# A change to a kernel

A Trainium2 kernel in raw Bass. Each change is traced through the code before it is run; then its result is given, and at the end why.

## The inputs

From the reference program:

~~~python
kernel_name = 'mk_xattn_ffn_d1_seqx_r4_10a197'
~~~

The reference program's inputs, by name, type and shape:

~~~text
x: float32 [16, 112, 256]
ctx_1024: float32 [16, 375, 256]
L0_xattn_w_sim: float32 [768]
L0_xattn_b_sim: float32 [1]
L0_xattn_W_qv: float32 [1024, 256]
L0_xattn_b_qv: float32 [256]
L0_ffn_ln1_w: float32 [4, 256]
L0_ffn_ln2_w: float32 [4, 256]
L0_ffn_wq: float32 [4, 256, 1024]
L0_ffn_wk: float32 [4, 256, 256]
L0_ffn_wv: float32 [4, 256, 256]
L0_ffn_wo: float32 [4, 1024, 256]
L0_ffn_wr: float32 [4, 256, 8]
L0_ffn_wg: float32 [4, 8, 256, 512]
L0_ffn_wu: float32 [4, 8, 256, 512]
L0_ffn_wd: float32 [4, 8, 512, 256]
~~~

## The kernel

This version passes the check below. Parts that the changes do not touch are left out, as marked.

~~~python
from contextlib import ExitStack
import concourse.bass as bass
from concourse import mybir
ALU = mybir.AluOpType
ACT = mybir.ActivationFunctionType
AX_X = mybir.AxisListType.X
F32 = mybir.dt.float32
BF16 = mybir.dt.bfloat16
U32 = mybir.dt.uint32
I32 = mybir.dt.int32
B, S, D = 16, 112, 256
CTX = 375
CR = 125
CB = CTX // CR
L, NH, NKV, HD = 4, 16, 4, 64
FF, E, TOPK = 512, 8, 2
# ... lines 17 to 20 left out
NP = B // PB
TN = PB * S
LEAD = 5
# ... lines 24 to 26 left out
PARTS = ((0, 9), (9, 12), (12, 16))
NPART = len(PARTS)
PN = max(z - a for a, z in PARTS)
WHOLE = -(-(PARTS[0][1] * S * TOPK - E * (SLOT - 1)) // SLOT)
NT = B * S * TOPK // SLOT + E - 1
TILES = ((NT + 1) // 2, NT // 2)
FIRST = PARTS[0][1] * S * TOPK // SLOT + E
FIRST2 = PARTS[1][1] * S * TOPK // SLOT + E
IN_TURN = 8
NK = NT - E
MA = PARTS[0][1] * S // SLOT
MORE = [-(-(z - PARTS[0][1]) * S // SLOT) for a, z in PARTS]
HROWS = NT * SLOT
assert NT % 2 == 1 and WHOLE % 2 == 0
DX = D + 4
EPS = 1e-05
# ... lines 43 to 48 stand in the diff
KP = KB * PAD
BLOCKS = [(i, j) for i in range(QB) for j in range(i + 1)]
C_ID, C_H = 0, 128
C_COS = C_H + PN
C_HEAD = C_COS
C_SIN = C_COS + S
C_LOW = C_SIN + S
C_ONE = C_LOW + S
C_E = C_ONE + 128
C_M = C_E + E
C_T = C_M + MA
C_ROWS = C_T + NK
C_CAUSAL = C_ROWS + 2 * S
C_G = C_CAUSAL + 2 * S
C_TRI = C_G + E
C_END = C_TRI + E * E
# ... lines 65 to 95 left out
        self.engine, self.sem, self.base, self.n = engine, sem, base, 0
# ... lines 97 to 100 left out
def xattn_ffn(nc, x, ctx_1024, w_sim, b_sim, W_qv, b_qv, ln1_w, ln2_w, wq, wk, wv, wo, wr, wg, wu, wd, const, out):
    with ExitStack() as stack:
# ... lines 103 to 157 left out
        prob = parena[:, :].rearrange("q (n k) -> q n k", n=NH)
# ... lines 159 to 213 left out
        rsum = sb("rsum", [S, 2, NH])
        rrec = sb("rrec", [S, NH])
# ... lines 216 to 221 left out
        ps = stack.enter_context(nc.psum_tensor("ps", [128, 8, 512], F32))
# ... lines 223 to 243 left out
        p_v, p_qk, p_sc, p_ot, p_wo, p_t2, p_lg, p_t1, p_rt = (sem(n) for n in (
            "p_v", "p_qk", "p_sc", "p_ot", "p_wo", "p_t2", "p_lg", "p_t1", "p_rt"))
        a_v, a_exp, a_ot, a_sq1, a_xn1, a_t1, a_sq2, a_t2, a_rt = (sem(n) for n in (
            "a_v", "a_exp", "a_ot", "a_sq1", "a_xn1", "a_t1", "a_sq2", "a_t2", "a_rt"))
        d_rope, d_max, d_sum, d_turn, d_wo, d_lg, d_x, d_yr, d_oh, d_rt, d_pos, d_te, d_out, d_gate = (sem(n) for n in (
            "d_rope", "d_max", "d_sum", "d_turn", "d_wo", "d_lg", "d_x", "d_yr", "d_oh", "d_rt", "d_pos", "d_te", "d_out", "d_gate"))
        m_tx, m_g, m_u, m_th, m_dn, moe_done = (sem(n) for n in ("m_tx", "m_g", "m_u", "m_th", "m_dn", "moe_done"))
# ... lines 251 to 262 left out
        def bc(ap, axis, shape):
            return ap.unsqueeze(axis).to_broadcast(shape)
# ... lines 265 to 280 left out
        def _(sp):
# ... lines 282 to 326 left out
            def regroup(l, b):
                sp.wait_ge(d_turn, l * 32 + 2 * b + 2)
                sp.wait_ge(p_ot, l * 32 + 2 * b)
# ... lines 330 to 439 left out
        def _(pool):
# ... lines 441 to 455 left out
            def row_factors(b, out):
                pool.wait_ge(var_ready[out], b + 1)
                eps(norm_factors(rstd[out][:, b:b + 1], moments[out][:, b, 1:2], GB))
                pool.tensor_scalar(shift[out][:, b:b + 1], moments[out][:, b, 0:1], rstd[out][:, b:b + 1], -1.0,
                                   ALU.mult, ALU.mult).then_inc(factors_ready[out], 1)
            def product(b):
# ... lines 462 to 464 left out
                pool.tensor_tensor(ehT[:, b % 4, :, :], encT[:, b % 8, :, :], hqT[:, b % 4, :, :], ALU.mult).then_inc(eh_ready, 1)
# ... lines 466 to 469 left out
            def arrange_weights(n, a0=0, a1=4 * KD):
# ... lines 471 to 473 left out
                for piece in range(a0, a1):
# ... lines 475 to 481 left out
                    last = pool.tensor_scalar(dst, src, -SCALE, None, ALU.mult)
# ... lines 483 to 508 left out
            def rows_in(l, b):
                pool.wait_ge(gathered[b % 2], (l - 1) * (16 * TOPK * B // 2) + (b // 2 + 1) * 16 * TOPK)
                row = x_sb[:, b, 0:D]
                for k in range(TOPK):
                    y = y_in[:, b % 2, k, :]
                    eps(pool.tensor_scalar(y, y, wts[:, b, k:k + 1], None, ALU.mult))
                    ins = pool.tensor_tensor(row, row, y, ALU.add)
                    if k == 0:
                        eps(ins)
                ins.then_inc(d_yr, 1)
                pool.wait_ge(d_yr, l * B + b + 1)
                pool.tensor_scalar(row, row, CLIP, -CLIP, ALU.min, ALU.max).then_inc(d_x, 1)
            def attention(l):
                for b in range(B):
                    g, odd = b // 2, b % 2
                    more = g + 1 < NP
                    if l and b + LEAD + 1 < B:
                        if b + LEAD + 1 == PARTS[0][1]:
                            stored(l, NT)
                        gather(l, b + LEAD + 1)
                    if odd and g + 2 < NP:
                        in_factors(l, g + 2)
                    if odd and more:
# ... lines 532 to 541 stand in the diff
                        scatter_first(l, 0, PARTS[0][1])
            def scatter_row(h, b, k):
                pool.indirect_dma_start(
                    out=sorted_x if h == 0 else sorted_x[0:HROWS - WHOLE * SLOT, :],
                    out_offset=bass.IndirectOffsetOnAxis(ap=pos_x[:, b, k:k + 1], axis=0),
                    in_=x_sb[:, b, :], in_offset=None).then_inc(scattered[min(h, 1)], 16)
            def scatter(h, b):
                for k in range(TOPK):
                    scatter_row(h, b, k)
            def scatter_first(l, a, z):
                if a == 0:
                    pool.wait_ge(d_pos, l * NPART + 1)
                    alone(pool)
                for b in range(a, z):
                    scatter(0, b)
            def move_rows(l):
# ... lines 558 to 628 left out
        def _(pe):
# ... lines 630 to 717 left out
            def scores(l, b, p):
# ... lines 719 to 721 left out
                pe.wait_ge(g_rope, l * 32 + g * 4 + 2 * p + 2)
                def out(j):
                    return ps[0:S, score_bank(b, p) + j, 0:GN].rearrange("q (h k) -> q h k", h=4)
                for part, k0, k1 in ((0, 0, 64), (1, 64, S)):
                    for j in range(2):
                        js = slice(64 * j, 64 * j + 64)
                        pe.matmul(out(j)[:, :, k0:k1], causal_b[js, part, :], bc(rows_b[js, part, k0:k1], 1, [64, 4, k1 - k0]),
                                  start=(part == 0), stop=False)
                for i in range(4):
                    for j in range(2):
                        js = slice(64 * j, 64 * j + 64)
                        last = pe.matmul(out(j)[:, i, :], qT[g % 2][js, 4 * p + i, u * S:u * S + S],
                                         keys[g % 2][js, p, u * S:u * S + S], start=False, stop=(i == 3))
                last.then_inc(p_sc, 1)
            def layer(l, last_layer):
# ... lines 737 to 749 stand in the diff
                                out = ps[64 * j:64 * j + 64, weigh_bank(b, p), 0:GN].rearrange("d (h q) -> d h q", h=4)
                                if q0 == 0:
                                    out = out[:, :, 0:96].rearrange("d h (i q) -> d i h q", i=3)
                                    moved = probT[0:S, 0:3, 4 * unit:4 * unit + 4, :]
                                else:
                                    out, moved = out[:, :, 96:S], probT[0:S, 3, 4 * unit:4 * unit + 4, 0:S - 96]
                                last = pe.matmul(out, v_s[:, b % 4, unit * HD:unit * HD + HD], moved, start=True, stop=True)
                        last.then_inc(p_ot, 1)
                def turn_x(b):
                    bank, c = turned_at(b)
                    pe.wait_ge(d_wo, l * B + b + 1)
                    for k in range(KD):
                        last = pe.transpose(ps[:, bank, c + k * S:c + k * S + S],
                                            x_sb[:, b, 0:D].rearrange("p (m k) -> p k m", k=KD)[:, k], ident[0:S, 0:S])
                    last.then_inc(p_t2, 1)
                def route_logits(b):
                    bank, c = logits_at(b)
                    pe.wait_ge(a_t2, l * B + b + 1)
                    if b:
                        pe.wait_ge(d_lg, l * B + b)
                    for k in range(KD):
# ... lines 771 to 783 stand in the diff
                    N = (PARTS[h][1] - PARTS[h][0]) * TOPK
                    out_w = (N + 1) * E
                    hot = oh_b[h][:, :, :].rearrange("p a e -> p (a e)")
                    pe.matmul(ps[0:S, bank, RANKS:RANKS + out_w], ones_b[:, :], hot[:, 0:out_w], start=True, stop=False)
                    for n in range(2, N + 1):
                        pe.matmul(ps[0:S, bank, RANKS + n * E:RANKS + out_w], ones_b[:, :], hot[:, E:E + out_w - n * E],
                                  start=False, stop=False)
                    pe.matmul(ps[0:S, bank, RANKS:RANKS + out_w], low_b[:, :], hot[:, E:E + out_w], start=False, stop=True).then_inc(p_rt, 1)
                wr_l = wr_s[:, bass.ds(l, 1), :, :].rearrange("p a k e -> p (a k) e")
                def turn_tile(T, u, n, bank=5, at=0):
                    if isinstance(T, int) and WHOLE <= T < WHOLE + 2:
                        pe.wait_ge(ld_late[u], (l + 1) * 16)
                    else:
                        late_one = 0 if isinstance(T, int) and T < WHOLE else 1
                        pe.wait_ge(ld_xe[u], (l * (TILES[u] - 1) - late_one) * 16 + n * 16)
# ... lines 799 to 854 left out
                    if 0 <= m < LOADS:
                        heads_of(n, 0, m, 7)
                def iteration(b):
                    g, odd = b // 2, b % 2
                    more = g + 1 < NP
                    if b:
                        pe.wait_ge(a_exp, l * 32 + (2 if b == 1 else 2 * b - 1))
                        scores(l, b, 0)
                        if b > 1:
                            pe.wait_ge(a_exp, l * 32 + 2 * b)
                        if b == RANK_STEP + 1:
                            pe.wait_ge(d_rt, l * NPART + 1)
                        if b == MID_STEP + 1:
                            pe.wait_ge(d_rt, l * NPART + 2)
                        scores(l, b, 1)
# ... lines 870 to 875 stand in the diff
                        pe.wait_ge(a_v, l * NP + g + 1)
                        heads_of(l, g + 1, 1, 5)
                    if more and odd:
                        pe.wait_ge(d_rope, l * 40 + (g + 1) * LOADS + 2)
                        heads_of(l, g + 1, 3, 5)
                        pe.wait_ge(d_rope, l * 40 + (g + 1) * LOADS + 3)
                        heads_of(l, g + 1, 4, 4)
# ... lines 883 to 889 stand in the diff
                        out_project(b - 2, 1)
                    if more and not odd:
                        pe.wait_ge(d_rope, l * 40 + (g + 1) * LOADS + 1)
                        heads_of(l, g + 1, 2, 4)
                    if more and odd:
                        pe.wait_ge(d_rope, l * 40 + (g + 1) * LOADS + 4)
                        values(l, g + 1, 5)
# ... lines 897 to 904 stand in the diff
                            norm_turn(l, g + 2, k, 4, k * TN)
                    if b == 1:
                        pe.wait_ge(moe_done, l + 1)
                    if b:
                        weigh(b - 1)
                    if b == RANK_STEP or b == MID_STEP:
                        pe.wait_ge(a_exp, l * 32 + 2 * b + 2)
                        count_rows(0 if b == RANK_STEP else 1, 3)
                def tile(T, u, n, early=False, end=False, count=False, routed=False):
                    e = expert_of(T)
                    pe.wait_ge(m_xT, l * NT + T + 1)
                    pe.wait_ge(m_h, l * NT + T - 1)
                    up(T, u, e, wg_s, 2 * u, m_g)
                    if routed:
                        turn_x(B - 1)
# ... lines 920 to 935 left out
                    if early and end:
                        pe.wait_ge(m_h, l * NT + NT - 1)
                        scores(l + 1, 0, 0)
                    if isinstance(T, int) and T <= EARLY:
                        down(T - 1, 1 - u, None, expert_of(T - 1))
                    elif not (isinstance(T, int) and T == EARLY + 1):
                        down(T - 2, u, n - 1 - u - EARLY // 2, expert_of(T - 2))
                def pair(i):
                    tile(i * 2, 0, i + 1)
                    tile(i * 2 + 1, 1, i + 2)
                for b in range(B):
                    iteration(b)
                pe.wait_ge(ld_mw, (l + 1) * 16 * 3 * E)
                pe.wait_ge(d_te, l * 2 + 1)
                e0, e1 = expert_of(0), expert_of(1)
# ... lines 951 to 959 stand in the diff
                weigh(B - 1)
# ... lines 961 to 967 stand in the diff
                    out_project(B - 1, p)
                down(0, 0, None, e0)
                tile(2, 0, 2, routed=True)
                tile(3, 1, 3, count=True)
                for i in range(2, WHOLE // 2):
                    pair(i)
                pe.wait_ge(d_te, l * 2 + 2)
                alone(pe)
                pair(WHOLE // 2)
                with pe.Fori(WHOLE // 2 + 1, AHEAD // 2) as i:
                    pair(i)
                for T in range(AHEAD, NT):
                    tile(T, T % 2, (T + 1) // 2 + 1, early=not last_layer, end=(T == NT - 1))
                turn_hidden(NT - 1)
                down(NT - 2, 1, HID, expert_of(NT - 2))
# ... lines 983 to 1032 left out
        def _(act):
# ... lines 1034 to 1091 left out
                scale = ln1T[:, l, k:k + 1] if isinstance(l, int) else ln1T[:, bass.ds(l, 1), k]
                act.activation(xnT[:, g % 2, k, :], ps[:, bank, at:at + TN], ACT.Copy, scale=scale).then_inc(a_t1, 1)
            def copy_values(l, g, bank):
                act.wait_ge(p_v, l * NP + g + 1)
                c = g % 2 * 2
                act.activation(v_s[:, c:c + 2, :], ps[0:S, bank, :].rearrange("p (u n) -> p u n", u=2), ACT.Copy).then_inc(a_v, 1)
            def exponents(l, b, p, n0=0, n1=8):
                act.wait_ge(d_max, l * 32 + 2 * b + p + 1)
                for n in range(8 * p + n0, 8 * p + n1):
                    bank, h = n // 4 + score_bank(b, p) - 2 * p, n % 4
                    last = act.activation(prob[0:S, n, 0:S], ps[0:S, bank, h * S:h * S + S], ACT.Exp, bias=nmax[:, b % 2, n:n + 1], scale=-1.0, accum_out=rsum[:, b % 2, n:n + 1])
                if n1 == 8:
                    last.then_inc(a_exp, 1)
            def scale_probs(l, b):
                act.wait_ge(d_sum, l * B + b + 1)
                for n in range(8, NH):
# ... lines 1108 to 1115 stand in the diff
                    if b:
                        act.wait_ge(a_sq2, l * B + b)
                    act.activation(xsq[1], x_sb[:, b, 0:D], ACT.Square, scale=1.0 / 16,
                                   accum_out=ms2[:, b:b + 1]).then_inc(a_sq2, 1)
                def copy_out(b):
                    bank, c = turned_at(b)
                    act.wait_ge(p_t2, l * B + b + 1)
                    if b:
                        act.wait_ge(p_lg, l * B + b)
                    for k in range(KD):
                        last = act.activation(x2T[:, k, :], ps[:, bank, c + k * S:c + k * S + S], ACT.Copy,
                                              scale=ln2T[:, bass.ds(l, 1), k])
                    last.then_inc(a_t2, 1)
                def gate_exponents(h):
                    act.wait_ge(d_gate, l * NPART + h + 1)
                    n = PARTS[h][1] - PARTS[h][0]
# ... lines 1132 to 1142 left out
                    if not (isinstance(T, int) and T == 0):
                        act.wait_ge(m_h, l * NT + T)
                    act.activation(th, ps[:, 2 * u, :], ACT.Tanh, scale=er[:, u, 0:1]).then_inc(m_tanh, 1)
                def copy_hidden(T):
                    act.wait_ge(m_th, l * (EARLY + 1) + min(T, EARLY) + 1)
                    if T:
                        act.wait_ge(m_dn, l * NT + (T if T < EARLY else T - 1))
                    act.activation(hidT if T < EARLY else hidT_last, ps[:, 4, :].rearrange("p (c t) -> p c t", c=4),
                                   ACT.Copy).then_inc(m_hT, 1)
                def iteration(b):
                    g, odd = b // 2, b % 2
                    if b > 1:
                        copy_outputs(b - 2, 0)
                        copy_outputs(b - 2, 1)
                    if b + LEAD - 1 < B:
# ... lines 1158 to 1163 stand in the diff
                    if odd and g + 2 < NP:
                        norm_in(l, g + 2)
# ... lines 1166 to 1173 stand in the diff
                    if b == B - 1:
                        act.wait_ge(m_tx, l * NT + 2)
                        copy_tile(0, 0, 5)
                        copy_tile(1, 1, 5, KD * SLOT)
                    if b > 1:
                        square_out(b - 2)
                    if b == RANK_STEP + 1:
                        gate_exponents(0)
                    if b == MID_STEP + 1:
                        gate_exponents(1)
                def early(T, place):
                    n, at = l + 1, T - AHEAD
                    if place == 0:
                        if at == 2:
                            square_in(n, 1)
# ... lines 1189 to 1206 left out
                def tile(T, u, routed=False, ahead=False, end=False):
                    tanh(T, u)
                    if routed:
                        copy_out(B - 1)
                    if isinstance(T, int) and T <= EARLY:
                        copy_hidden(T - 1)
                    if routed:
                        square_out(B - 1)
                    if ahead:
                        early(T, 0)
                    if not end:
                        copy_tile(T + 1, 1 - u)
                    if ahead:
                        early(T, 1)
                for b in range(B):
                    iteration(b)
                copy_outputs(B - 2, 0)
# ... lines 1224 to 1229 stand in the diff
                copy_hidden(0)
                copy_out(B - 2)
                square_out(B - 2)
                copy_tile(2, 0)
                tile(2, 0, routed=True)
                tile(3, 1)
                gate_exponents(2)
                for T in range(4, EARLY + 2):
                    tile(T, T % 2)
                with act.Fori(EARLY // 2 + 1, AHEAD // 2) as i:
                    tile(i * 2, 0)
                    tile(i * 2 + 1, 1)
                for T in range(AHEAD, NT):
                    tile(T, T % 2, ahead=not last_layer, end=(T == NT - 1))
                copy_hidden(NT - 1)
# ... lines 1245 to 1304 left out
        def _(dve):
# ... lines 1306 to 1318 left out
            def row_max(b):
                dve.wait_ge(sim_done, b + 1)
                step(dve.tensor_reduce(row_top[:, b:b + 1], ps[0:S, 3, 0:CTX], AX_X, ALU.max))
                dve.tensor_scalar(row_neg[:, b:b + 1], row_top[:, b:b + 1], -1.0, None, ALU.mult).then_inc(max_ready, 1)
                dve.scalar_tensor_tensor(out=simmax[:, b:b + 1], in0=row_top[:, b:b + 1], scalar=bsim[:, :],
                                         in1=simrow[:, b:b + 1], op0=ALU.add, op1=ALU.add).then_inc(max_ready, 1)
            def scale_batt(m):
                dve.wait_ge(bt_exp, m + 1)
                step(dve.reciprocal(batt_rec[:, m:m + 1], batt_sum[:, m:m + 1]))
                dve.tensor_scalar(batt_row, batt_row, batt_rec[:, m:m + 1], None, ALU.mult).then_inc(bt_row, 1)
            def mix_weights(b):
# ... lines 1330 to 1335 left out
                for k in range(KD):
                    last = dve.scalar_tensor_tensor(out=wmix[:, b % 2, k, :], in0=wqv[:, 6 + k, :], scalar=hcT[:, b, k:k + 1],
                                                    in1=wqv[:, k, :], op0=ALU.mult, op1=ALU.add)
                last.then_inc(wm_ready, 1)
            def reciprocals(b):
                dve.wait_ge(exp_done, b + 1)
                dve.reciprocal(row_rec[:, b:b + 1], row_sum[:, b:b + 1]).then_inc(rec_ready, 1)
            def row_weights(b):
# ... lines 1344 to 1346 left out
                step(dve.scalar_tensor_tensor(out=scratch, in0=enc[:, b, :], scalar=1.0, in1=w1row, op0=ALU.mult, op1=ALU.mult,
                                              accum_out=simrow[:, b:b + 1]))
            def weigh_rows(b):
                dve.wait_ge(encT_ready, b + 1)
                for k in range(KD):
                    last = dve.tensor_scalar(e3T[:, k, :], encT[:, b % 8, k, :], wsT[:, 2, k:k + 1],
                                             wsT[:, 1, k:k + 1], ALU.mult, ALU.add)
                last.then_inc(e3_ready, 1)
            def batt_max(m):
# ... lines 1356 to 1359 left out
                dve.tensor_scalar(batt_neg[:, m:m + 1], batt_top[:, m:m + 1], -1.0, None, ALU.mult).then_inc(bt_top, 1)
# ... lines 1361 to 1366 left out
            def combine(step, l, b):
# ... lines 1368 to 1374 left out
                step(dve.scalar_tensor_tensor(out=row, in0=rows[0], scalar=wts[:, b, 0:1], in1=row, op0=ALU.mult, op1=ALU.add))
                dve.scalar_tensor_tensor(out=row, in0=rows[1], scalar=wts[:, b, 1:2], in1=row,
                                         op0=ALU.mult, op1=ALU.add).then_inc(d_yr, 1)
                dve.wait_ge(d_yr, l * B + b + 1)
            def rows_in(step, l, b):
                combine(step, l, b)
                dve.tensor_scalar(x_sb[:, b, 0:D], x_sb[:, b, 0:D], CLIP, -CLIP, ALU.min, ALU.max).then_inc(d_x, 1)
            def rotate(step, l, g, m, bank, between=None):
                dve.wait_ge(p_qk, l * 40 + g * LOADS + m + 1)
                out_c = k_flat[g % 2] if m == 0 else q_flat[g % 2][:, (m - 1) * GN:m * GN]
                def tokens(t):
                    return t.rearrange("p (b t) -> p b t", b=GB)
                if m == 0 and not (isinstance(l, int) and l == 0 and g == 0):
                    dve.wait_ge(g_rope, l * 32 + g * 4)
                if m == 2:
                    dve.wait_ge(d_rope, l * 40 + g * LOADS + 1)
                if m > 2:
                    dve.wait_ge(g_rope, l * 32 + g * 4 + m - 2)
                alone(dve)
                dve.stream_shuffle(rope[m % 2][:, :], ps[:, bank, 0:GN], [(i + 16) % 32 for i in range(32)]).then_inc(step.sem, 1)
                step.n += 1
                dve.tensor_tensor(tokens(out_c), tokens(ps[:, bank, 0:GN]), bc(cst[:, C_COS:C_COS + S], 1, [128, GB, S]), ALU.mult)
                dve.wait_ge(step.sem, step.base + step.n)
                ins = dve.tensor_tensor(tokens(rope[m % 2][:, :]), tokens(rope[m % 2][:, :]),
                                        bc(cst[:, C_SIN:C_SIN + S], 1, [128, GB, S]), ALU.mult)
                if m == 0:
                    if between and g > 1:
                        ins.then_inc(step.sem, 1)
                        step.n += 1
                        between(2 * g - 3)
                        dve.wait_ge(step.sem, step.base + step.n)
                    else:
                        step(ins)
                    ins = dve.tensor_tensor(out_c, out_c, rope[0][:, :], ALU.add)
                ins.then_inc(d_rope, 1)
            def maxima(step, l, b, p):
                dve.wait_ge(p_sc, l * 32 + 2 * b + p + 1)
                hs = slice(8 * p, 8 * p + 8)
                dve.tensor_reduce(nmax[:, b % 2, hs].rearrange("p (n h) -> p n h", n=2), heads(b, p), AX_X, ALU.min).then_inc(d_max, 1)
            def layer(l, last_layer):
                step = Steps(dve, dv, DVE_LEAD + (DVE_FIRST + (l - 1) * DVE_LAYER if l else 0))
# ... lines 1416 to 1426 stand in the diff
                    if b:
                        dve.wait_ge(ld_pt, (l * B + b - 1 + p) * 16 * len(BLOCKS))
                    elif l:
                        for u in range(2):
                            dve.wait_ge(st_ye[u], l * 16 * TILES[u] + 16)
                    else:
                        for u in range(2):
                            dve.wait_ge(st_ye[u], 16)
                    hs = slice(8 * p, 8 * p + 8)
                    dve.transpose(turned[:, 2 if p else b % 2, :, :, :],
                                  prob[:, hs, :].rearrange("q n (j k) -> q j n k", j=KB)).then_inc(d_turn, 1)
                def add_attention(b):
                    dve.wait_ge(p_wo, l * B + b + 1)
                    bank, c = out_at(b)
                    step(dve.tensor_tensor(x_sb[:, b, 0:D], ps[0:S, bank, c:c + D], x_sb[:, b, 0:D], ALU.add))
                    dve.tensor_scalar(x_sb[:, b, 0:D], x_sb[:, b, 0:D], CLIP, -CLIP, ALU.min, ALU.max).then_inc(d_wo, 1)
# ... lines 1443 to 1457 left out
                def choose(h):
                    b0, b1 = PARTS[h]
                    n, N, hs = b1 - b0, (b1 - b0) * TOPK, slice(b0, b1)
                    hot = hot_all[:, 0:N * E].rearrange("p (a e) -> p a e", e=E)
                    idxf = idxf_all[:, 0:N]
                    step(dve.tensor_copy(idxf.rearrange("p (b k) -> p b k", k=TOPK), idx[:, hs, 0:TOPK]))
                    step(dve.tensor_tensor(hot, bc(idxf, 2, [S, N, E]), bc(cst[0:S, C_E:C_E + E], 1, [S, N, E]), ALU.is_equal))
                    step(dve.tensor_copy(oh_b[h][:, 1:N + 1, :], hot))
                    dve.sem_inc(d_oh, 1)
                def factors(h):
                    b0, b1 = PARTS[h]
                    n, hs = b1 - b0, slice(b0, b1)
                    dve.wait_ge(g_r2, l * NPART + h + 1)
                    dve.tensor_tensor(gate[:, 0, 0:n], top[:, hs, 1], top[:, hs, 0], ALU.subtract)
                    dve.tensor_copy(x_sb[:, hs, D], r2[:, 0:n])
                    step(dve.tensor_scalar(x_sb[:, hs, D + 1], r2[:, 0:n], 0.5, None, ALU.mult))
                    step(dve.tensor_tensor(x_sb[:, hs, D + 2], r2[:, 0:n], x_sb[:, hs, D + 1], ALU.mult))
                    dve.tensor_tensor(gate[:, 0, 0:n], gate[:, 0, 0:n], r2[:, 0:n], ALU.mult).then_inc(d_gate, 1)
                def running(out, values):
                    step(dve.tensor_tensor(tri[:, :, :], bc(values, 1, [S, E, E]),
                                           cst[0:S, C_TRI:C_END].rearrange("p (a e) -> p a e", e=E), ALU.mult))
                    step(dve.tensor_reduce(out, tri[:, :, :], AX_X, ALU.add))
                def spread(row, N):
                    return bc(row, 1, [S, N, E])
                def copy_ranks(h, bank):
                    N = (PARTS[h][1] - PARTS[h][0]) * TOPK
# ... lines 1484 to 1486 left out
                def tiles_of_first():
                    N = PARTS[0][1] * TOPK
                    total = rank_all[:, N * E:(N + 1) * E]
                    step(dve.tensor_tensor(cnt[:, :, :], bc(total, 2, [S, E, MA]), bc(cst[0:S, C_M:C_M + MA], 1, [S, E, MA]), ALU.is_ge))
                    step(dve.tensor_reduce(whole[:, :], cnt[:, :, :], AX_X, ALU.add))
                def starts_of_first():
                    N = PARTS[0][1] * TOPK
                    total = rank_all[:, N * E:(N + 1) * E]
                    running(ends[:, 0, :], whole[:, :])
                    fit = tef[:, 0:WHOLE, 0:E]
                    step(dve.tensor_tensor(fit, bc(ends[0:1, 0, :], 1, [1, WHOLE, E]),
                                           bc(cst[0:1, C_T:C_T + WHOLE], 2, [1, WHOLE, E]), ALU.is_le))
                    step(dve.tensor_reduce(tes[:, 0:WHOLE], fit, AX_X, ALU.add))
                    dve.tensor_copy(tile_e[:, 0:WHOLE], tes[:, 0:WHOLE]).then_inc(d_te, 1)
                    step(dve.tensor_scalar(whole[:, :], whole[:, :], float(SLOT), None, ALU.mult))
                    step(dve.tensor_tensor(over[:, :], total, whole[:, :], ALU.subtract))
                    step(dve.scalar_tensor_tensor(out=first[:, :], in0=ends[:, 0, :], scalar=float(SLOT), in1=whole[:, :],
                                                  op0=ALU.mult, op1=ALU.subtract))
                    step(dve.tensor_tensor(jump[:, :], cst[0:S, C_G:C_G + E], whole[:, :], ALU.subtract))
                    step(dve.tensor_tensor(jump[:, :], jump[:, :], first[:, :], ALU.subtract))
                def place_first(part):
                    N = PARTS[0][1] * TOPK
                    rank = rank_all[:, 0:N * E].rearrange("p (a e) -> p a e", e=E)
                    mask = mask_all[:, 0:N * E].rearrange("p (a e) -> p a e", e=E)
                    far = jump_all[:, 0:N * E].rearrange("p (a e) -> p a e", e=E)
                    if part == 1:
                        step(dve.tensor_tensor(rank, rank, spread(jump[:, :], N), ALU.add))
                        step(dve.tensor_tensor(rank, rank, far, ALU.add))
                        places(0, rank)
                        return
                    step(dve.tensor_tensor(mask, rank, spread(whole[:, :], N), ALU.is_lt))
                    step(dve.tensor_tensor(rank, rank, spread(first[:, :], N), ALU.add))
                    step(dve.tensor_scalar(far, rank, float(WHOLE * SLOT), float(E * SLOT), ALU.is_ge, ALU.mult))
                    step(dve.tensor_tensor(far, far, spread(jump[:, :], N), ALU.subtract))
                    step(dve.tensor_tensor(far, far, mask, ALU.mult))
                def tiles_of_middle():
                    N = (PARTS[1][1] - PARTS[1][0]) * TOPK
# ... lines 1524 to 1526 left out
                    step(dve.tensor_tensor(count, bc(rank[:, N, :], 2, [S, E, MORE[1]]),
                                           bc(cst[0:S, C_M:C_M + MORE[1]], 1, [S, E, MORE[1]]), ALU.is_gt))
# ... lines 1529 to 1532 left out
                    step(dve.scalar_tensor_tensor(out=far_mid[:, :], in0=far_mid[:, :], scalar=float(SLOT), in1=cst[0:S, C_G:C_G + E],
                                                  op0=ALU.mult, op1=ALU.subtract))
                    step(dve.tensor_scalar(far_mid[:, :], far_mid[:, :], float((E - 1) * SLOT), None, ALU.add))
                def place_middle():
                    N = (PARTS[1][1] - PARTS[1][0]) * TOPK
# ... lines 1538 to 1541 left out
                    step(dve.tensor_tensor(far, far, spread(far_mid[:, :], N), ALU.mult))
# ... lines 1543 to 1545 left out
                def open_tiles():
                    step(dve.tensor_scalar(limit[:, :], extra[:, :], float(SLOT), float(SLOT), ALU.mult, ALU.add))
                    step(dve.scalar_tensor_tensor(out=near[:, :], in0=extra[:, :], scalar=0.0, in1=far_mid[:, :],
                                                  op0=ALU.is_gt, op1=ALU.mult))
                    step(dve.tensor_tensor(base[:, :], cst[0:S, C_G:C_G + E], near[:, :], ALU.add))
                def tiles_of_last():
                    N = (PARTS[2][1] - PARTS[2][0]) * TOPK
# ... lines 1553 to 1555 left out
                    step(dve.tensor_tensor(count, bc(rank[:, N, :], 2, [S, E, MORE[2]]),
                                           bc(cst[0:S, C_M:C_M + MORE[2]], 1, [S, E, MORE[2]]), ALU.is_gt))
# ... lines 1558 to 1562 left out
                    step(dve.scalar_tensor_tensor(out=jump[:, :], in0=jump[:, :], scalar=float(SLOT), in1=base[:, :],
                                                  op0=ALU.mult, op1=ALU.subtract))
                    step(dve.scalar_tensor_tensor(out=jump[:, :], in0=jump[:, :], scalar=float(E * SLOT), in1=limit[:, :],
                                                  op0=ALU.add, op1=ALU.subtract))
                def place_last():
                    N = (PARTS[2][1] - PARTS[2][0]) * TOPK
# ... lines 1569 to 1571 left out
                    step(dve.tensor_tensor(far, far, spread(jump[:, :], N), ALU.mult))
# ... lines 1573 to 1575 left out
                def experts_of_later():
                    T = NK - WHOLE
                    step(dve.tensor_tensor(tef[:, :, :], bc(ends[0:1, :, :].rearrange("p a e -> p (a e)"), 1, [1, T, NPART * E]),
                                           bc(cst[0:1, C_T + WHOLE:C_T + NK], 2, [1, T, NPART * E]), ALU.is_le))
                    step(dve.tensor_reduce(tes[:, :], tef[:, :, :], AX_X, ALU.add))
                    for h in range(1, NPART):
                        step(dve.tensor_scalar(tew[:, h - 1, :], tes[:, :], float(h * E), float(E), ALU.is_ge, ALU.mult))
# ... lines 1583 to 1585 left out
                def places(h, rank):
                    b0, b1 = PARTS[h]
                    N = (b1 - b0) * TOPK
                    hot = hot_all[:, 0:N * E].rearrange("p (a e) -> p a e", e=E)
                    y, x = (t[:, b0:b1, :].rearrange("p b k -> p (b k)") for t in (pos, pos_x))
                    step(dve.tensor_tensor(rank, rank, hot, ALU.mult))
                    step(dve.tensor_reduce(posf[:, 0:N], rank, AX_X, ALU.add))
                    step(dve.tensor_copy(y, posf[:, 0:N]))
                    step(dve.tensor_scalar(posn[:, 0:N], y, SLOT - 1, None, ALU.bitwise_and))
                    step(dve.tensor_scalar(posn[:, 0:N], posn[:, 0:N], 2.0, float((NT - 1) * SLOT), ALU.mult, ALU.add))
                    dve.tensor_tensor(x, posn[:, 0:N], y, ALU.subtract).then_inc(d_pos, 1)
                def gates(h):
                    b0, b1 = PARTS[h]
                    n, hs = b1 - b0, slice(b0, b1)
                    dve.wait_ge(a_rt, l * NPART + h + 1)
                    step(dve.tensor_scalar(gate[:, 0, 0:n], gate[:, 1, 0:n], 1.0, None, ALU.add))
                    step(dve.reciprocal(wts[:, hs, 0], gate[:, 0, 0:n]))
                    step(dve.tensor_tensor(wts[:, hs, 1], wts[:, hs, 0], gate[:, 1, 0:n], ALU.mult))
                for b in range(B):
                    g, odd = b // 2, b % 2
                    more = g + 1 < NP
                    if b:
                        maxima(step, l, b, 0)
# ... lines 1609 to 1630 stand in the diff
                        choose(1)
# ... lines 1632 to 1642 stand in the diff
                        place_middle()
                    if l == 0 and b == 0:
                        dve.wait_ge(x_ready, B)
                        dve.sem_inc(d_x, B - LEAD)
                        dve.sem_inc(d_yr, B - LEAD)
                    if b == RANK_STEP:
                        copy_ranks(0, 3)
                        tiles_of_first()
                    if b == RANK_STEP + 1:
                        place_first(0)
                    if b == MID_STEP:
                        copy_ranks(1, 3)
                def hidden(T, u):
                    inner = Steps(dve, dm, l * NT + T)
                    dve.wait_ge(m_tanh, l * NT + T + 1)
                    inner(dve.scalar_tensor_tensor(out=th, in0=th, scalar=1.0, in1=ps[:, 2 * u, :], op0=ALU.add, op1=ALU.mult))
                    dve.wait_ge(m_u, l * NT + T + 1)
                    dve.scalar_tensor_tensor(out=hid, in0=th, scalar=er[:, u, 1:2], in1=ps[:, 2 * u + 1, :],
                                             op0=ALU.mult, op1=ALU.mult).then_inc(m_h, 1)
# ... lines 1662 to 1679 left out
                def early(T):
                    n, at = l + 1, T - AHEAD
                    if 3 <= at < 3 + LOADS:
                        rotate(step, n, 0, at - 3, 7)
                    if at < LEAD:
                        rows_in(step, n, at)
# ... lines 1686 to 1760 left out
            for i in range(-4, B):
# ... lines 1762 to 1787 left out
                if i >= HEAD_STEP:
                    rotate(turns, 0, 0, i - HEAD_STEP, 7)
            mix_weights(B - 3)
            dve.wait_ge(x_ready, LEAD)
            dve.sem_inc(d_x, LEAD)
            dve.sem_inc(d_yr, LEAD)
# ... lines 1794 to 1809 left out
RANK_STEP = PARTS[0][1] + 2
# ... lines 1811 to 1835 left out
~~~

## The check

Each version is built for the chip and then run in the instruction-level simulator with its race detector on. The run must end, and the outputs must be finite and agree with the reference within bounds. A version can fail by a data race, a semaphore race, a deadlock, NaN or inf, wrong values, a read of memory that it has not written, or a refusal by the build. The simulator fills memory that was never written with NaN and refuses most reads of bytes that still belong to an earlier tile.

## Change 1, to the kernel above

~~~diff
--- before.py
+++ after.py
@@ -43,6 +43,7 @@
 CLIP = 100.0
 FAR = 1.0e9
 SCALE = float(HD) ** -0.5
+HALVES = (1, 0)
 KB = 4
 QB = 4
 PAD = 32
@@ -532,10 +533,11 @@
                         add_rotated(l, g + 1, 3)
                     if more:
                         add_rotated(l, g + 1, 4 if odd else 1)
-                    if l and b + LEAD < B:
-                        rows_in(l, b + LEAD)
                     if more and not odd:
                         add_rotated(l, g + 1, 2)
+                    if l and b + LEAD < B:
+                        pool.wait_ge(d_turn, l * 32 + 2 * b + 1)
+                        rows_in(l, b + LEAD)
                     if b == PARTS[0][1] + 1:
                         out_factors(l, 0)
                     if b == RANK_STEP + 2:
@@ -737,13 +739,13 @@
                 def weigh(b):
                     pe.wait_ge(ld_pt, (l * B + b + 1) * 16 * len(BLOCKS))
                     pe.wait_ge(a_v, l * NP + b // 2 + 1)
-                    if 0 < b < B - 1:
-                        pe.wait_ge(d_wo, l * B + b)
                     if b == B - 1:
                         pe.wait_ge(m_xT, l * NT + 2)
-                    for p in range(2):
-                        if p and b:
-                            pe.wait_ge(a_t2, l * B + min(b, B - 2))
+                    for p in HALVES:
+                        if p and b > 1:
+                            pe.wait_ge(a_t2, l * B + b - 1)
+                        if not p and 0 < b < B - 1:
+                            pe.wait_ge(d_wo, l * B + b)
                         for q0 in (0, 96):
                             for j in range(2):
                                 unit = 2 * p + j
@@ -771,13 +773,14 @@
                         last = pe.matmul(ps[0:S, bank, c:c + E], x2T[:, k, :], wr_l[:, k, :],
                                          start=(k == 0), stop=(k == KD - 1))
                     last.then_inc(p_lg, 1)
-                def out_project(b, p):
-                    pe.wait_ge(a_ot, l * 32 + 2 * b + p + 1)
+                def out_project(b, n):
+                    p = HALVES[n]
+                    pe.wait_ge(a_ot, l * 32 + 2 * b + 2)
                     bank, c = out_at(b)
                     for i in range(4):
                         last = pe.matmul(ps[0:S, bank, c:c + D], oT[:, p, i * S:i * S + S], wo_s[:, 4 * p + i, :],
-                                         start=(p == 0 and i == 0), stop=(p == 1 and i == 3))
-                    if p:
+                                         start=(n == 0 and i == 0), stop=(n == 1 and i == 3))
+                    if n:
                         last.then_inc(p_wo, 1)
                 def count_rows(h, bank):
                     pe.wait_ge(d_oh, l * NPART + h + 1)
@@ -870,6 +873,9 @@
                     else:
                         pe.wait_ge(ld_wv, (l + 1) * 16)
                         values(l, 0, 7)
+                    if b > 2:
+                        pe.wait_ge(a_ot, l * 32 + 2 * b - 2)
+                        turn_x(b - 3)
                     if more and not odd:
                         pe.wait_ge(a_t1, l * B + 2 * (g + 1) + 2)
                         heads_of(l, g + 1, 0, 4)
@@ -883,7 +889,6 @@
                     if b == 2:
                         pe.wait_ge(ld_wo, (l + 1) * 16 * 4)
                     if b > 2:
-                        pe.wait_ge(a_ot, l * 32 + 2 * b - 3)
                         route_logits(b - 3)
                     if b > 1:
                         out_project(b - 2, 0)
@@ -897,8 +902,6 @@
                     if b == B - 1:
                         for T in range(2):
                             turn_tile(T, T, 1, 5, T * KD * SLOT)
-                    if b > 1:
-                        turn_x(b - 2)
                     if odd and g + 2 < NP:
                         pe.wait_ge(d_rope, l * 40 + (g + 1) * LOADS + 5)
                         for k in range(KD):
@@ -951,9 +954,10 @@
                 pe.wait_ge(m_xT, l * NT + 2)
                 up(0, 0, e0, wg_s, 0, m_g)
                 up(0, 0, e0, wu_s, 1, m_u)
+                pe.wait_ge(a_ot, l * 32 + 2 * B - 2)
+                turn_x(B - 3)
                 pe.wait_ge(d_rt, l * NPART + 2)
                 up(1, 1, e1, wg_s, 2, m_g)
-                pe.wait_ge(a_ot, l * 32 + 2 * B - 3)
                 route_logits(B - 3)
                 for p in range(2):
                     out_project(B - 2, p)
@@ -961,7 +965,7 @@
                 turn_hidden(0)
                 up(1, 1, e1, wu_s, 3, m_u)
                 turn_x(B - 2)
-                pe.wait_ge(a_ot, l * 32 + 2 * B - 1)
+                pe.wait_ge(a_ot, l * 32 + 2 * B)
                 turn_tile(2, 0, 2)
                 route_logits(B - 2)
                 for p in range(2):
@@ -1108,8 +1112,9 @@
                     last = act.activation(prob[0:S, n, 0:S], prob[0:S, n, 0:S], ACT.Copy, scale=rrec[:, n:n + 1])
                 last.then_inc(a_norm, 1)
             def layer(l, last_layer):
-                def copy_outputs(b, p):
-                    act.wait_ge(p_ot, l * 32 + 2 * b + p + 1)
+                def copy_outputs(b, n):
+                    p = HALVES[n]
+                    act.wait_ge(p_ot, l * 32 + 2 * b + n + 1)
                     act.activation(oT[:, p, :], ps[:, weigh_bank(b, p), 0:GN], ACT.Copy).then_inc(a_ot, 1)
                 def square_out(b):
                     act.wait_ge(d_wo, l * B + b + 1)
@@ -1158,6 +1163,8 @@
                         square_in(l, b + LEAD - 1)
                     if b:
                         exponents(l, b, 0)
+                        if b > 2:
+                            copy_out(b - 3)
                         exponents(l, b, 1)
                     else:
                         copy_values(l, 0, 7)
@@ -1166,8 +1173,6 @@
                     if odd and g + 1 < NP:
                         copy_values(l, g + 1, 5)
                     scale_probs(l, b)
-                    if b > 1:
-                        copy_out(b - 2)
                     if odd and g + 2 < NP:
                         for k in range(KD):
                             copy_in(l, g + 2, k, 4, k * TN)
@@ -1224,6 +1229,7 @@
                 copy_outputs(B - 2, 1)
                 act.wait_ge(d_turn, l * 32 + 32)
                 tanh(0, 0)
+                copy_out(B - 3)
                 tanh(1, 1)
                 copy_outputs(B - 1, 0)
                 copy_outputs(B - 1, 1)
@@ -1416,11 +1422,13 @@
                 def sums(b, p):
                     dve.wait_ge(a_exp, l * 32 + 2 * b + p + 1)
                     hs = slice(8 * p, 8 * p + 8)
+                    ins = dve.reciprocal(rrec[:, hs], rsum[:, b % 2, hs])
                     if p:
-                        dve.reciprocal(rrec[:, hs], rsum[:, b % 2, hs]).then_inc(d_sum, 1)
+                        ins.then_inc(d_sum, 1)
                     else:
-                        step(dve.reciprocal(rrec[:, hs], rsum[:, b % 2, hs]))
-                        step(dve.tensor_tensor(prob[0:S, hs, 0:S], prob[0:S, hs, 0:S], bc(rrec[:, hs], 2, [S, 8, S]), ALU.mult))
+                        step(ins)
+                def scale_first(b):
+                    step(dve.tensor_tensor(prob[0:S, 0:8, 0:S], prob[0:S, 0:8, 0:S], bc(rrec[:, 0:8], 2, [S, 8, S]), ALU.mult))
                 def turn_probs(b, p):
                     if p:
                         dve.wait_ge(a_norm, l * B + b + 1)
@@ -1609,22 +1617,22 @@
                         if b == MID_STEP:
                             gates(0)
                         maxima(step, l, b, 1)
-                    if b == RANK_STEP + 2:
-                        place_first(1)
                     if b == MID_STEP + 1:
                         tiles_of_middle()
                     if more:
                         rotate(step, l, g + 1, 3 if odd else 0, 5 if odd else 4)
+                        rotate(step, l, g + 1, 4 if odd else 1, 4 if odd else 5)
                     sums(b, 0)
-                    if more:
-                        rotate(step, l, g + 1, 4 if odd else 1, 4 if odd else 5)
                     sums(b, 1)
+                    scale_first(b)
                     if b > 2:
                         take_logits(b - 3)
                     if b > 1:
                         add_attention(b - 2)
                     if b > 2:
                         top_two(b - 3)
+                    if b == RANK_STEP + 2:
+                        place_first(1)
                     if b == RANK_STEP:
                         choose(0)
                     if b == MID_STEP:
@@ -1632,11 +1640,11 @@
                     turn_probs(b, 0)
                     if b == RANK_STEP:
                         factors(0)
-                    if b == RANK_STEP + 1:
-                        starts_of_first()
                     if more and not odd:
                         rotate(step, l, g + 1, 2, 4)
                     turn_probs(b, 1)
+                    if b == RANK_STEP + 1:
+                        starts_of_first()
                     if b == MID_STEP + 1:
                         factors(1)
                         copy_factors(0, 0)
~~~

### Trace

1. Hunks, in order.
- `HALVES = (1, 0)` is a new global.
- Pool: `rows_in(l, b + LEAD)` moves behind `add_rotated(..., 2)` and gains a wait on `d_turn`.
- PE `weigh`: half 1 goes first. The `d_wo` wait moves to half 0, and the `a_t2` target drops to `b - 1`.
- `out_project(b, n)`: start and stop follow n, and the wait is `a_ot` 2b+2.
- PE: `turn_x` moves from row b-2 to row b-3 and stands earlier, with `a_ot` 2b-2 before it. The wait 2b-3 goes. The tail gets `turn_x(B - 3)`.
- ACT: `copy_outputs` follows HALVES. `copy_out(b - 3)` stands between the two `exponents`, and the tail gains `copy_out(B - 3)`.
- DVE: `scale_first` is split from `sums`. The second `rotate`, `place_first(1)` and `starts_of_first` move.

2. Do the two orders of halves agree? PE writes `weigh_bank(b, 1)`, raises `p_ot` to 2b+1, writes `weigh_bank(b, 0)`, then raises it to 2b+2. `copy_outputs(b, 0)` has p = 1 and waits 2b+1; n = 1 has p = 0 and waits 2b+2. `out_project(b, 0)` reads `oT[:, 1]` with `wo_s[4..7]` and start; n = 1 reads `oT[:, 0]` with stop and raises `p_wo`. All eight products land in one group, and only the summation order differs.

3. Is `oT[:, 1]` overwritten too early, now that half 1 has no `d_wo` wait? In PE iteration b+1, `out_project(b - 1, 0)` and `(b - 1, 1)` are issued before `weigh(b)`. ACT writes `oT[:, 1]` only after `p_ot` 2b+1, raised by a later matmul. The Trainium skill's TensorE page says matmuls start and complete in program order, so the reads are over.

4. Which banks did the removed waits protect? The bank functions are left out, so the kernel's waits must tell. Before the change `route_logits(b - 3)` followed `a_ot` 2b-3, which covers only the copy of half 0. Logits in the half 1 bank would have met ACT's read of that bank in the passing version. So the logits are in the half 0 bank or in a third one. In `weigh(b)`, half 0 waits `d_wo` l*B+b, that is `add_attention(b - 1)`. DVE runs `take_logits(b - 2)` just before it, so the reads of output and logits are both covered.

5. Half 1 against the turned rows. `weigh(b)` runs in iteration b+1, after `turn_x(b - 2)`. It waits `a_t2` b-1, the count after `copy_out(b - 2)`. First trips: iteration 2 has no `turn_x`, and `weigh(1)` skips the wait. Iteration 3 has `turn_x(0)`, and `weigh(2)` waits 1. Iteration 15 has `turn_x(12)`, and `weigh(14)` waits 13. Tail: `turn_x(13)`, and `weigh(15)` waits 14. The counts match.

6. Does `turn_x(b - 3)` find its bank free? `a_ot` 2b-2 means both copies of row b-2 are over; `weigh(b - 1)` is not yet issued. Its own `d_wo` wait of b-2 is met in DVE iteration b-1. The removed `a_ot` 2b-3 is implied by 2b-2, earlier in the same PE stream.

7. x2T is a single buffer. `copy_out(b - 3)` waits `p_t2` b-2 and `p_lg` b-3, the latter from `route_logits(b - 4)` in the preceding iteration. `route_logits(b - 3)` waits `a_t2` b-2. There is no early overwrite and no missed count.

8. Can ACT stall between its exponents? It needs PE's `turn_x(b - 3)`, which stands after `scores(l, b, 1)`. Those scores wait `a_exp` 2b from iteration b-1. At b = 12 and at MID_STEP+1 they also wait `d_rt`, raised by `copy_ranks` at the end of the previous DVE iteration. The `a_ot` value comes at ACT's iteration start. Nothing there needs `exponents(b, 1)`, so the chain closes. `count_rows` waits `a_exp` 2b+2 only after `weigh(b - 1)`.

9. Tail, B = 16. PE: both `up(0)`, `a_ot` 30, `turn_x(13)`, `up(1)` gate, `route_logits(13)`, `out_project(14)`. ACT: copies of row 14, `tanh(0, 0)`, `copy_out(13)`, `tanh(1, 1)`, copies of row 15. `turn_x(13)` needs `d_wo` 14 from DVE iteration 15, and `copy_out(13)` needs `p_lg` 13 from PE iteration 15. `a_t2` 14 then releases both `route_logits(13)` and `weigh(15)`. `turn_tile(2, 0, 2)` uses bank 5 and formerly needed the first copy of row 15. Half 0 is now copied second, and the wait went from 31 to 32 accordingly.

10. DVE sums. `sums(b, 0)` steps its reciprocal, `sums(b, 1)` raises `d_sum`, and `scale_first` reads `rrec[:, 0:8]`, which the first step closed. It is stepped itself before `turn_probs(b, 0)` transposes those eight heads. `rrec[:, 8:16]` is rewritten only after `turn_probs(b - 1, 1)` waited `a_norm`. The number of steps per row stays two, so DVE_LAYER holds.

11. The rotate moved before `sums`. At odd b, `rotate(4)` waits `g_rope` +2, from Pool's `add_rotated(2)` in the even iteration; PE's `heads_of(4)` waits `d_rope` +3, already there. At even b, `rotate(1)` needs PE's heads 1, which waits `a_v`, raised in ACT's previous odd iteration. Neither needs this row's sums.

12. The Pool wait. `rows_in` waits `d_turn` 2b+1, from `turn_probs(b, 0)`. At even b, `add_rotated(2)` before it already needs the `rotate(2)` that DVE issues after that transpose. At odd b, DVE reaches the transpose needing only rotations 3 and 4 and rows earlier than b. ACT's `square_in(b + LEAD - 1)` needs the preceding Pool iteration, with `d_turn` 2b-1. For the last such trip, b = 10, `out_factors` follows, but `factors(0)` is at b = 11. No cycle; the count of `eps` steps is the same.

13. Routing moves. `starts_of_first` at b = 12 still precedes `place_first(0)` at that iteration's end. `place_first(1)` at b = 13 precedes `choose(1)` at MID_STEP, which rewrites `hot_all`, and `copy_ranks(1)`. Pool's wait on `d_pos` 1 comes after `add_rotated(4)`, so DVE's rotations do not depend on it. PE's waits on `d_te` stand after its last row iteration; on the printed lines the later increment harms nobody.

14. SP `regroup(l, b)` waits `p_ot` 2b, both halves of row b-1, so the reversed order does not expose `probT`.

15. Weighing. Every shifted count matched. The riskiest access is `weigh(b)` half 1 writing its bank and releasing `oT[:, 1]` without `d_wo`; `pe.wait_ge(a_t2, l * B + b - 1)` and PE's matmul order close it. The unseen bank functions leave some doubt, mostly of a race. The forecast is a pass.

Verdict before the run: it passes the check (chance of passing: 81 in 100).

### Result

The version passed the check. It also gave the right result on a Trainium2 chip.

## Why change 1 passed

A near version failed with a data race:

~~~text
PsumBankConflict: PSUM bank conflict (core 0): Activation READ(ps) and the earlier PE WRITE(ps) both use PSUM bank 5, partitions 0-31, and nothing orders them: the earlier instruction is PE instruction #1406 and engine Activation is only synchronized with PE instructions through #1396.
Prior Instruction I-6095 :  PE Matmult out=[dt.float32@ps_set+2688:[[4096, 128], [1, 128]]] in=[dt.float32@cst_set:[[1163, 128], [1, 128]], dt.float32@xe0_set+1:[[260, 128], [2, 128]]] start_tensor_calc=True stop_tensor_calc=True is_transpose=True tile_size=(128, 128) tile_position=(0, 0)  update:S[m_tx]++1
[cut]
~~~

From that version to this one:

~~~diff
--- before.py
+++ after.py
@@ -966,5 +966,5 @@
                 up(1, 1, e1, wu_s, 3, m_u)
                 turn_x(B - 2)
-                pe.wait_ge(a_ot, l * 32 + 2 * B - 1)
+                pe.wait_ge(a_ot, l * 32 + 2 * B)
                 turn_tile(2, 0, 2)
                 route_logits(B - 2)
~~~

Reversing the halves moves ACT's reading order. `p = HALVES[n]` in `copy_outputs` makes half 1 of the last row the copy that brings `a_ot` to 31. Half 0 is the copy that brings it to 32. `turn_tile(2, 0, 2)` writes bank 5 by its default `bank=5`.

In the code before the change, half 0 was copied first, so a wait for `2 * B - 1` = 31 covered its copy. Here `pe.wait_ge(a_ot, l * 32 + 2 * B)` holds the transposes until both copies are over.

The near version differs in that target alone: it waits for 31. Its message names PE #1406, a transpose from `xe0_set` that raises `m_tx` and writes `ps_set+2688`. That is bank 5 (2688 = 5 * 512 + 128), column 128, so likely the k = 1 transpose of `turn_tile(2, 0, 2)`. The Activation read is likely `copy_outputs(B - 1, 1)`, which reads half 0. ACT is ordered with PE only through #1396, likely the last matmul of `weigh(B - 1)`. `weigh_bank` is left out; the message puts the read in bank 5.

The deciding rule comes from the message: two engines may not use one PSUM bank on the same partitions unordered. The Trainium skill's PSUM page says such an overlap raises an error on the chip and spoils data. The near version on a chip: not run.

The trace in hindsight. The forecast was right. Step 9 decided it: half 0 "is now copied second, and the wait went from 31 to 32 accordingly".

Step 11 is false in "raised in ACT's previous odd iteration": at b = 0 the value `l * NP + 1` comes from `copy_values(l, 0, 7)` in ACT's iteration 0.

Step 12 is false in "needing only rotations 3 and 4 and rows earlier than b": `sums(b, 0)` and `sums(b, 1)` wait for `a_exp` 2b+1 and 2b+2, row b's own exponents. No cycle follows.

Step 4 placed the logits bank by inference from the earlier waits, and step 13 took MID_STEP's place without its printed value. Step 15 left the unseen bank functions open; the simulator run found no conflict in them.

To carry over. When a change swaps the order in which halves are copied out of PSUM, recount each semaphore target that meant only the first copy, and check which bank that copy now frees for the next matmul or transpose.
